# A change to a kernel

A Trainium2 kernel in raw Bass. Each change is traced through the code before it is run; then its result is given, and at the end why.

## The inputs

The reference program's inputs, by name, type and shape:

~~~text
x: float32 [512, 1024]
src: int32 [8192]
dst: int32 [8192]
L0_gnn_W_hh: float32 [2048, 1024]
L0_gnn_b_hh: float32 [1024]
L0_gnn_W_oo: float32 [2048, 1024]
L0_gnn_b_oo: float32 [1024]
L0_gnn_W_ho: float32 [2048, 1024]
L0_gnn_b_ho: float32 [1024]
L0_gnn_W_a: float32 [1024, 1]
L0_gnn_b_a: float32 [1]
L0_gnn_W_hn: float32 [2048, 1024]
L0_gnn_b_hn: float32 [1024]
L0_gnn_W_on: float32 [2048, 1024]
L0_gnn_b_on: float32 [1024]
L1_gnn_W: float32 [1024, 1024]
L1_gnn_b: float32 [1024]
~~~

## The kernel

This version passes the check below. Parts that the changes do not touch are left out, as marked.

~~~python
from contextlib import ExitStack
import concourse.bass as bass
from concourse import mybir
P = 128
FB = 512
ALU = mybir.AluOpType
ACT = mybir.ActivationFunctionType
AX = mybir.AxisListType
F32 = mybir.dt.float32
F32R = mybir.dt.float32r
U16 = mybir.dt.uint16
BF16 = mybir.dt.bfloat16
FP16 = mybir.dt.float16
I32 = mybir.dt.int32
U32 = mybir.dt.uint32
E_HH, E_OO = 256, 1280
NH = 128
EPS = 1e-5
TINY = 1e-30
BIG = 1e30
def gnn_kernel(nc, x, src, dst, W_hh, b_hh, W_oo, b_oo, W_ho, b_ho, W_a, b_a,
               W_hn, b_hn, W_on, b_on, W1t, b1, out):
    N, D = x.shape
    E = src.shape[0]
    NM = N // P
    KT = D // P
    NN = D // FB
    ET = E // P
    T_HH, T_OO = E_HH // P, E_OO // P
    T_HO = ET - T_HH - T_OO
    EARLY = T_HH + T_OO
    assert NM == 4 and KT == 8 and NN == 2 and N == FB and NH == P
    with ExitStack() as ctx:
        def sem(name):
            return ctx.enter_context(nc.semaphore(name))
        BASE = 16512
        assert BASE >= nc.sbuf_base
        at = {}
        def sb(name, shape, dt, size=None, over=None, shift=0):
            width = mybir.dt.size(dt)
            for n in shape[1:]:
                width *= n
            if over is None:
                off = at.get("end", BASE)
                at["end"] = off + -(-(size or width) // 32) * 32
            else:
                off = at[over] + shift
            at[name] = off
            return nc.alloc_sbuf_tensor_at(name, shape, dt, offset=off)
        actT_h = sb("actT_h", [P, KT, N], F32R)
        actT_l = sb("actT_l", [P, KT, N], F32R)
# ... lines 52 to 54 left out
        RAW = 8
        raw = sb("raw", [P, RAW, FB], F32)
        GB = 8
# ... lines 58 to 60 left out
        OS = 4
        G, TC = 8, 7
# ... lines 63 to 70 left out
        zeros_r = sb("zeros_r", [P, N], BF16)
        rows_i = sb("rows_i", [ET, 2, P], I32, over="logit_d")
        rows_f = sb("rows_f", [ET, 3, P], F32, over="logit_d", shift=8 * P)
        span = sb("span", [ET, 2], F32)
        span_b = sb("span_b", [ET, 2], F32)
        base = sb("base", [ET, 1], F32)
        code = sb("code", [ET, 1], F32)
        GROUPS = {g: -(-ET // g) for g in (G, TC)}
# ... lines 79 to 82 left out
        if at["end"] - at["pow8"] < 4 * N // 2:
            at["end"] = at["pow8"] + 4 * N // 2
        newton = sb("newton", [P, N // 2], F32, over="pow8")
        pack_i = {g: sb(f"pack{g}_i", [1, GROUPS[g]], I32) for g in (G, TC)}
        node_f = sb("node_f", [P, ET, 3], F32)
        tabl_f = sb("tabl_f", [P, ET, 2], F32, over="logit_d", shift=20 * P)
        tabl_i = sb("tabl_i", [P, ET, 2], U32)
        lg = sb("lg", [P, ET], F32)
# ... lines 91 to 98 left out
        mx = sb("mx", [P, NM], F32)
        nmx = sb("nmx", [P, NM], F32)
        den3 = sb("den3", [P, NM, 3], F32)
        den = sb("den", [P, NM], F32)
        rden = sb("rden", [P, NM], F32)
        rowid = sb("rowid", [P, NM], F32)
        ones = sb("ones", [P, 1], F32)
        minus = sb("minus", [P, 1], F32)
        var_e = sb("var_e", [P, NM], F32)
        rs_in = sb("rs_in", [P, NM], F32)
        rs_root = sb("rs_root", [P, NM], F32)
        rs_t = sb("rs_t", [P, NM], F32)
        dinv = sb("dinv", [P, NM], F32)
        wrow = sb("wrow", [P, NM], F32)
        assert at["end"] <= nc.sbuf_usable_end
        hrow_h = sb("hrow_h", [P, NM, D], F32R, over="gath")
        hrow_l = sb("hrow_l", [P, NM, D], F32R, over="gath", shift=4 * NM * D)
        attT_h = sb("attT_h", [P, NM, N], F32R, over="logit_d", shift=4 * NM * N)
        attT_l = sb("attT_l", [P, NM, N], F32R, over="logit_d", shift=8 * NM * N)
        mask_b = [sb("mask_ho", [P, NM, N], BF16, over="logit_d", shift=4 * (2 * NM * N + 2 * N)),
                  sb("mask_oo", [P, NM, N], BF16, over="bias2", shift=4 * D),
                  sb("mask_hh", [P, NM, N], BF16, over="bias2")]
        adj = sb("adj", [P, NM, N], F32, over="stage")
        adj_h = sb("adj_h", [P, NM, N], F32R, over="logit_d")
        adj_l = sb("adj_l", [P, NM, N], F32R, over="count_d")
        ps = ctx.enter_context(nc.psum_tensor("ps", [P, 8, FB], F32))
        tab_a = nc.dram_tensor("tab_a", [3 * N, D], F32).ap()
        tab_b = nc.dram_tensor("tab_b", [3 * N, D], F32).ap()
        top_d = nc.dram_tensor("top_d", [N, D], F32).ap()
        s_x = [sem(f"x_loaded{m}") for m in range(NM)]
        s_idx = sem("edges_loaded")
        s_const = sem("consts_loaded")
        s_bias = sem("bias_loaded")
        s_raw = [sem(f"raw_loaded{i}") for i in range(RAW)]
        s_high = sem("w_high_ready")
        s_low = sem("w_low_ready")
        s_slot = sem("w_slots_free")
        s_bank = sem("table_banks_done")
        s_copied = sem("table_banks_free")
        s_st = [sem(f"stage_stored{i}") for i in range(4)]
        s_topl = [sem(f"top_loaded{m}") for m in range(NM)]
        s_mask = sem("masks_ready")
        s_part = sem("onehot_parts_ready")
        s_pool = sem("pool_chain")
        s_gconst = sem("consts_made")
        s_v = sem("vector_chain")
        s_rsin = sem("rsqrt_input")
        s_root = sem("square_roots")
        s_h = sem("h_rows")
        s_norm = sem("h_normed")
        s_tp = sem("transposed_banks")
        s_th = sem("transposed_high")
        s_tl = sem("transposed_low")
        s_idxT = sem("edges_transposed")
        s_spanok = sem("edge_blocks_ready")
        s_idxok = sem("edges_ready")
        s_ga = [sem(f"gathered_src{i}") for i in range(GB)]
        s_g = [sem(f"gathered{i}") for i in range(GB)]
        s_cdone = sem("counts_ready")
        s_ccopy = sem("counts_copied")
        s_edge = sem("gather_slots_free")
        s_sum = sem("edge_rows_summed")
        s_oh = sem("onehots_ready")
        s_ohu = sem("onehot_slots_free")
        s_seed = sem("inverse_seeds")
# ... lines 164 to 173 left out
        s_updbank = sem("last_update_banks")
        s_lastbank = sem("last_output_banks")
        s_bsum = sem("update_summed")
        s_adj = sem("adj_ready")
        s_adjs = sem("adj_split")
        s_deg = sem("deg_banks")
        s_dinv = sem("dinv_ready")
        s_out = sem("out_rows")
        s_outst = [sem(f"out_stored{i}") for i in range(2 * NM)]
        def passes(hi, lo, mh, ml):
            return ((hi, mh), (hi, ml), (lo, mh))
        block = ctx.enter_context(nc.Block())
        KINDS = ((W_ho, b_ho), (W_oo, b_oo), (W_hh, b_hh))
        TILES = (T_HO, T_OO, T_HH)
        CH_EDGE = 3 * 2 * NN
        hn, on = (W_hn, (0,)), (W_on, (1, 2, 3))
        NODE = [[(w, r, n, ms) for (w, ms), n in order]
                for r, order in ((0, ((on, 0), (hn, 0), (hn, 1), (on, 1))), (D, ((hn, 0), (hn, 1), (on, 0), (on, 1))))]
        PLAIN = [q for q in range(T_HO + T_OO) if q % 2]
        USES = [(q, e) for q in range(ET) for e in ((0, 1) if q in PLAIN else (0,))]
        USE = {u: c for c, u in enumerate(USES)}
        ADDED = {q: sum(1 for p in range(q + 1) if p not in PLAIN and USE[p, 0] % GB == USE[q, 0] % GB) for q in range(ET)}
        TP_H = KT
        TP_ATT = TP_H + NM
        TP_Z = TP_ATT + KT
        @block.sync
        def _(sp):
            for m in range(NM):
                sp.dma_start(gath[:, m, :], x[m * P:(m + 1) * P, :]).then_inc(s_x[m], 16)
            def load(w, row, n, q, k):
                sp.wait_ge(s_low, q * KT + k + 1)
                sp.dma_start(raw[:, k % RAW, :], w[bass.ds(row + k * P, P), n * FB:(n + 1) * FB]).then_inc(s_raw[k % RAW], 16)
            for t, (w, _) in enumerate(KINDS):
                with sp.Fori(0, 2) as half:
                    for n in range(NN):
                        for k in range(KT):
                            load(w, half * D, n, (half * NN + n) + t * 2 * NN, k)
            q = CH_EDGE
            for w, row, n in [c[:3] for c in NODE[0] + NODE[1]] + [(W1t, 0, n) for n in range(NN)]:
                for k in range(KT):
                    load(w, row, n, q, k)
                q += 1
            for n in range(NN):
                for m in range(NM):
                    i = n * NM + m
                    sp.wait_ge(s_out, i + 1)
                    sp.dma_start(out[m * P:(m + 1) * P, n * FB:(n + 1) * FB], topsum[:, m, n * FB:(n + 1) * FB]).then_inc(s_outst[i], 16)
            for i in range(2 * NM):
                sp.wait_ge(s_outst[i], 16)
        @block.gpsimd
        def _(pool):
            nc.gpsimd.iota(iota_f[:, :], [[1, N]], base=0, channel_multiplier=0,
                           allow_small_or_imprecise_dtypes=True).then_inc(s_gconst, 1)
            nc.gpsimd.memset(zeros_r[:, :], 0.0).then_inc(s_gconst, 1)
            nc.gpsimd.memset(ident[:, :], 0.0).then_inc(s_pool, 1)
            pool.wait_ge(s_pool, 1)
# ... lines 230 to 244 left out
            def bias(place, b):
                pool.dma_start(bias2[:, place, :], b.rearrange("(a d) -> a d", a=1).partition_broadcast(P)).then_inc(s_bias, 16)
# ... lines 247 to 249 left out
            def slot_free(c):
                if c >= GB:
                    pool.wait_ge(s_edge, GB + USES[c - GB][0] + 1)
            def gather_src(q, kinds):
                c = USE[q, 0]
                slot_free(c)
                pool.indirect_dma_start(out=gath[:, c % GB, :], out_offset=None, in_=tab_a[0:kinds * N, :],
                                        in_offset=bass.IndirectOffsetOnAxis(ap=tabl_i[:, q, 0:1], axis=0)).then_inc(s_ga[c % GB], 16)
            def gather_dst(q, kinds):
                c = USE[q, 1]
                slot_free(c)
                pool.indirect_dma_start(out=gath[:, c % GB, :], out_offset=None, in_=tab_b[0:kinds * N, :],
                                        in_offset=bass.IndirectOffsetOnAxis(ap=tabl_i[:, q, 1:2], axis=0)).then_inc(s_ga[c % GB], 16)
            def gather_add(q, kinds):
                c = USE[q, 0]
                pool.wait_ge(s_ga[c % GB], c // GB * 16 + 16)
                pool.indirect_dma_start(out=gath[:, c % GB, :], out_offset=None, in_=tab_b[0:kinds * N, :],
                                        in_offset=bass.IndirectOffsetOnAxis(ap=tabl_i[:, q, 1:2], axis=0),
                                        compute_op=ALU.add).then_inc(s_g[c % GB], 16)
            def tables_landed(kinds):
                for i in range(4):
                    pool.wait_ge(s_st[i], 64 * kinds)
            def kinds_of(q):
                return 1 if q < T_HO else 2 if q < T_HO + T_OO else 3
            LAG = 2
            FIRST = 5
# ... lines 276 to 298 left out
            for i in range(4):
                pool.wait_ge(s_st[i], 16 * (CH_EDGE + 2))
            bias(0, b_hn)
            bias(1, b_on)
# ... lines 303 to 308 left out
            bias(0, b1)
        def chunk_done(eng, q):
            eng.wait_ge(s_slot, KT + q * KT + KT)
        def bank_done(eng, q, m):
            if m < NM - 1:
                eng.wait_ge(s_bank, q * (NM - 1) + m + 1)
            else:
                chunk_done(eng, q)
        FIRST_COUNTS = 2
        LAST_COUNTS = FIRST_COUNTS + ET // (2 * KT) - 1
        SUM_AT = {(6 + i, k): i * TC + k for i in range(6) for k in range(TC)}
# ... lines 320 to 325 left out
        EARLIER = 12
        EDGE_AT = {divmod(c * KT + k - EARLIER, KT): q for (c, k), q in SUM_AT.items() if q < ET - 2} | {(14, 0): ET - 2, (14, 1): ET - 1}
        ONEHOT_AT = {divmod(c * KT + k - 1, KT): q for (c, k), q in SUM_AT.items() if q < ET - 2} | {(14, 6): ET - 2, (14, 7): ET - 1}
        SPLIT_AT = {}
# ... lines 330 to 337 left out
        LAST_OF_KIND = (T_HO - 1, T_HO + T_OO - 1, ET - 1)
        SEED_AT = dict(zip([divmod(6 * KT + i, KT) for i in range(18)], [(f, j) for f in range(3) for j in range(6)]))
        def is_a(q):
            return q // NN % 2 == 0
        @block.scalar
        def _(act):
# ... lines 344 to 349 left out
            def root(i):
                act.wait_ge(s_rsin, i + 1)
                nc.scalar.activation(rs_root[:, :], rs_in[:, :], ACT.Sqrt).then_inc(s_root, 1)
# ... lines 353 to 356 left out
            def high(dst, b, count):
                act.wait_ge(s_tp, count)
                nc.scalar.copy(dst, ps[:, b, :]).then_inc(s_th, 1)
            for k in range(KT):
                high(actT_h[:, k, :], k, k + 1)
            def round_w(q, k):
                act.wait_ge(s_raw[k % RAW], (q * (KT // RAW) + k // RAW) * 16 + 16)
                act.wait_ge(s_slot, q * KT + k + 1)
                nc.scalar.copy(ring_h[:, k, :], raw[:, k % RAW, :]).then_inc(s_high, 1)
            def counts(t):
                act.wait_ge(s_cdone, t + 1)
                nc.scalar.copy(count_d[:, t, :, :], ps[:, 0:NM, :]).then_inc(s_ccopy, 1)
            def table(q, m):
                n, r = q % NN, q // 4 * N + m * P
                return (tab_a if is_a(q) else tab_b)[r:r + P, n * FB:(n + 1) * FB]
            def copy_a(q):
                for m in range(NM):
                    bank_done(act, q, m)
                    if q:
                        act.wait_ge(s_st[m], q * 16)
                    nc.scalar.copy(stage[:, m, :], ps[:, NM + m, :]).then_inc(s_copied, 1)
                    act.wait_ge(s_copied, NM + q * NM + m + 1)
                    act.dma_start(table(q, m), stage[:, m, :]).then_inc(s_st[m], 16)
            def store_b(q):
                for m in range(NM):
                    act.wait_ge(s_copied, NM + q * NM + m + 1)
                    act.dma_start(table(q, m), stage[:, m, :]).then_inc(s_st[m], 16)
            top_at = [0]
            def copy_top(c):
                chunk_done(act, CH_EDGE + c)
                for m in NODE[0][c][3]:
                    i = top_at[0]
                    top_at[0] += 1
                    n = NODE[0][c][2]
                    act.wait_ge(s_st[i % 4], 16 * (CH_EDGE + i // 4))
                    nc.scalar.copy(stage[:, i % 4, :], ps[:, NM + m, :]).then_inc(s_copied, 1)
                    act.wait_ge(s_copied, NM + CH_EDGE * NM + i + 1)
                    act.dma_start(top_d[m * P:(m + 1) * P, n * FB:(n + 1) * FB], stage[:, i % 4, :]).then_inc(s_st[i % 4], 16)
            def logit_parts(q):
                act.wait_ge(s_oh, ET + q + 1)
                s = SLOT[q]
                for i in (1, 2, 0):
                    ins = nc.scalar.mul(onehot[:, s, 1 + i, :], onehot[:, s, 1, :], lgs[:, i, q:q + 1])
                ins.then_inc(s_part, 1)
            def rounds(p, end):
                for i in range(p, end):
                    round_w(i // KT, i % KT)
            def seed(f, j):
                t, h = divmod(j, 2)
                place = logit_d[:, t, 2 * h:2 * h + 2, :]
                if f == 0:
                    nc.scalar.activation(place, count_d[:, t, 2 * h:2 * h + 2, :], ACT.Relu, bias=minus[:, :]).then_inc(s_seed, 1)
                else:
                    act.wait_ge(s_seed, (f - 1) * 6 + j + 1)
                    if f == 1:
                        nc.scalar.activation(place, place, ACT.Ln, bias=ones[:, :]).then_inc(s_seed, 1)
                    else:
                        nc.scalar.activation(place, place, ACT.Exp, scale=-1.0).then_inc(s_seed, 1)
            AHEAD = 2
            def edge_chunk(q):
                for k in range(KT):
                    if q * KT + k + AHEAD < (CH_EDGE + 4) * KT:
                        rounds(q * KT + k + AHEAD, q * KT + k + AHEAD + 1)
                    if (q, k) in SUM_AT:
                        logit_parts(SUM_AT[q, k])
                    if (q, k) in SEED_AT:
                        seed(*SEED_AT[q, k])
                    if k == 2 and q:
                        if q > CH_EDGE:
                            copy_top(q - 1 - CH_EDGE)
                        elif is_a(q - 1):
                            copy_a(q - 1)
                    if k == 4 and 0 < q <= CH_EDGE and not is_a(q - 1):
                        store_b(q - 1)
                    if (q, k) == (LAST_COUNTS, 3):
                        counts(0)
                    if (q, k) == (LAST_COUNTS, 7):
                        counts(1)
                        counts(2)
            rounds(0, AHEAD)
            for q in range(CH_EDGE + 4):
                edge_chunk(q)
            q = CH_EDGE + 4
            act.wait_ge(s_edge, ET + GB)
            for m in range(NM):
# ... lines 442 to 454 left out
            for k in range(KT):
                if k == 3:
                    root(1)
                if k < 4:
                    round_w(q, k)
                high(actT_h[:, k, :], k, TP_ATT + k + 1)
            rounds(q * KT + 4, (q + 1) * KT)
            act.wait_ge(s_adj, 1)
# ... lines 463 to 474 left out
        def _(pe):
# ... lines 476 to 478 left out
            def codes(g, size):
                return nc.values_load_multi_w_load_instructions(
                    pack_i[size][0:1, bass.ds(g, 1)], engines=[mybir.EngineType.PE], min_val=0, max_val=8 ** size - 1,
                    skip_runtime_bounds_check_because="the codes are packed on the chip, 3 bits each")[1][0]
            def accumulate(code, t, s, parts):
                lo = code >> (3 * t)
                def block(j):
                    for i in range(parts):
                        mm = nc.tensor.matmul(ps[:, bass.ds((lo + j) & 3, 1), :].rearrange("p a n -> p (a n)"),
                                              onehot[:, s, 1 + i, j * P:(j + 1) * P], onehot[:, s, 0, :],
                                              start=False, stop=False, skip_group_check=True)
                    return mm
                with pe.If((lo & 4) > 0):
                    for j in range(1, NM):
                        block(j)
                block(0).then_inc(s_ohu, 1)
            def open_banks():
                for b in range(NM):
                    nc.tensor.matmul(ps[:, b, :], zeros_r[:, 0:P], zeros_r[:, :], start=True, stop=False, skip_group_check=True)
            def open_masked(t):
                pe.wait_ge(s_mask, t + 1)
                for b in range(NM):
                    nc.tensor.matmul(ps[:, b, :], ident_b[:, :], mask_b[t][:, b, :], start=True, stop=False, skip_group_check=True)
            def close_banks(done):
                for b in range(NM):
                    mm = nc.tensor.matmul(ps[:, b, :], zeros_r[:, 0:P], zeros_r[:, :], start=False, stop=True, skip_group_check=True)
                mm.then_inc(done, 1)
            pe.wait_ge(s_h, NM)
            for k in range(KT):
                for m in range(NM):
                    mm = nc.tensor.transpose(ps[:, k, m * P:(m + 1) * P], hrow[:, m, k * P:(k + 1) * P], ident[:, :])
                mm.then_inc(s_tp, 1)
            pe.wait_ge(s_tl, TP_H)
            def product(b, pairs):
                for i, (w, v) in enumerate(pairs):
                    mm = nc.tensor.matmul(ps[:, b, :], w, v, start=(i == 0), stop=(i == len(pairs) - 1))
                return mm
            def chunk(q, first, ms, bank_free=None, before=None, after=None, counted=False):
                for k in range(KT):
                    if before:
                        before(k)
                    pe.wait_ge(s_low, RAW + q * KT + k + 1)
                    for m in ms:
                        if k == 0 and bank_free:
                            bank_free(m)
                        for i, (w, v) in enumerate(passes(actT_h[:, k, m * P:(m + 1) * P], actT_l[:, k, m * P:(m + 1) * P],
                                                          ring_h[:, k, :], ring_l[:, k, :])):
                            mm = nc.tensor.matmul(ps[:, first + m, :], w, v, start=(k == 0 and i == 0),
                                                  stop=(k == KT - 1 and i == 2))
                        if counted and k == KT - 1 and m < NM - 1:
                            mm.then_inc(s_bank, 1)
                    mm.then_inc(s_slot, 1)
                    if after:
                        after(k)
            def edge_chunk(q, before=None, after=None):
                chunk(q, NM, range(NM), lambda m: pe.wait_ge(s_copied, q * NM + m + 1), before, after, counted=True)
            reg = [None]
            def count_tiles(g0, k):
                if k % 4 == 0:
                    reg[0] = codes(g0 + k // 4, G)
                for j in range(2):
                    t = 2 * k + j
                    pe.wait_ge(s_oh, g0 * G + t + 1)
                    accumulate(reg[0], t % G, t % OS, 1)
            def last_counts(k):
                for j in range(2):
                    t = 2 * k + j
                    q = ET - 2 * G + t
                    if q == T_HO or q == T_HO + T_OO:
                        kind = 1 if q == T_HO else 2
                        pe.wait_ge(s_ccopy, kind)
                        open_banks()
# ... lines 551 to 556 left out
            def add_logits(q, place, s):
                pe.wait_ge(s_part, q + 1)
                accumulate(reg[0], place, s, 3)
            def uniform_sums(i, k):
                if k == 0:
                    reg[0] = codes(i, TC)
                if k < TC:
                    add_logits(i * TC + k, k, k % OS)
            def last_sums(c, k):
                q = SUM_AT.get((c, k))
                if q is None:
                    return
                if q in (T_HO, T_HO + T_OO):
                    t = 1 if q == T_HO else 2
                    pe.wait_ge(s_kfree, NM * t)
                    open_masked(t)
                if q % TC == 0 or (c, k) == (12, 0) or q in (T_HO, T_HO + T_OO):
                    reg[0] = codes(q // TC, TC)
                add_logits(q, q % TC, SLOT[q])
                if q in LAST_OF_KIND:
                    close_banks(s_kind)
            edge_chunk(0)
            pe.wait_ge(s_idxT, 1)
            for j in range(3):
                nc.tensor.transpose(ps[:, 0, j * ET:(j + 1) * ET], rows_f[:, j, :], ident[0:ET, 0:ET])
            nc.tensor.transpose(ps[0:1, 1, 0:ET], code[:, :], ident[0:ET, 0:ET]).then_inc(s_idxT, 1)
            edge_chunk(1)
            pe.wait_ge(s_spanok, 1)
            open_banks()
            with pe.Fori(0, 3) as c:
                edge_chunk(c + FIRST_COUNTS, after=lambda k: count_tiles(c * 2, k))
            edge_chunk(LAST_COUNTS, after=last_counts)
            pe.wait_ge(s_ccopy, 3)
            open_masked(0)
            with pe.Fori(0, 6) as i:
                edge_chunk(i + 6, before=lambda k: uniform_sums(i, k))
            q = CH_EDGE
            base = NM + NM * CH_EDGE
            waits = (NM * CH_EDGE + 1, None, base + 4, None)
            for c, (_, _, _, ms) in enumerate(NODE[0]):
                free = None
                if waits[c]:
                    free = lambda m: pe.wait_ge(s_copied, waits[c] + (m if c == 0 else 0))
                chunk(q + c, NM, ms, free, before=lambda k: last_sums(q + c, k))
            pe.wait_ge(s_kfree, 3 * NM)
            q += 4
            for m in range(NM):
                pe.wait_ge(s_att, m + 1)
                for k in range(NM):
                    mm = nc.tensor.transpose(ps[:, k, m * P:(m + 1) * P], logit_d[:, 0, m, k * P:(k + 1) * P], ident[:, :])
                    if m == NM - 1:
                        mm.then_inc(s_tp, 1)
            pe.wait_ge(s_tl, TP_ATT)
            pe.wait_ge(s_hr_l, NM)
            for f in range(KT):
                if f == 1:
                    pe.wait_ge(s_copied, base + 8)
                if f == 3:
                    pe.wait_ge(s_adj, 1)
                    for m in range(NM):
                        for k in range(NM):
                            mm = nc.tensor.matmul(ps[:, 6, m:m + 1], adj[:, k, m * P:(m + 1) * P], ones[:, :], start=(k == 0), stop=(k == NM - 1))
                    mm.then_inc(s_deg, 1)
                if f == 6:
                    pe.wait_ge(s_dinv, 1)
                    for m in range(NM):
                        for k in range(NM):
                            mm = nc.tensor.matmul(ps[:, 7, m:m + 1], adj[:, k, m * P:(m + 1) * P], dinv[:, k:k + 1], start=(k == 0), stop=(k == NM - 1))
                    mm.then_inc(s_deg, 1)
                if f == 7:
                    pe.wait_ge(s_dinv, 2)
                c = slice(f * P, (f + 1) * P)
                product(f, [p for k in range(NM) for p in passes(hrow_h[:, k, c], hrow_l[:, k, c], attT_h[:, k, :], attT_l[:, k, :])]
                        ).then_inc(s_tp, 1)
            pe.wait_ge(s_tl, TP_Z)
            for c, (_, _, n, ms) in enumerate(NODE[1][:3]):
                chunk(q + c, n * NM, ms)
            q += 3
            for m in NODE[1][3][3]:
                for k in range(KT):
                    pe.wait_ge(s_low, RAW + q * KT + k + 1)
                    for i, (w, v) in enumerate(passes(actT_h[:, k, m * P:(m + 1) * P], actT_l[:, k, m * P:(m + 1) * P],
                                                      ring_h[:, k, :], ring_l[:, k, :])):
                        mm = nc.tensor.matmul(ps[:, NM + m, :], w, v, start=(k == 0 and i == 0), stop=(k == KT - 1 and i == 2))
                    if m == NM - 1:
                        mm.then_inc(s_slot, 1)
                    elif k == KT - 1:
                        mm.then_inc(s_updbank, 1)
            q += 1
            pe.wait_ge(s_bsum, 8)
            pe.wait_ge(s_adjs, 2)
            for k in range(NM):
                pe.wait_ge(s_hr_l, NM + k + 1)
                for f in range(NM):
                    c = slice(f * P, (f + 1) * P)
                    for i, (w, v) in enumerate(passes(hrow_h[:, k, c], hrow_l[:, k, c], adj_h[:, k, :], adj_l[:, k, :])):
                        mm = nc.tensor.matmul(ps[:, f, :], w, v, start=(k == 0 and i == 0), stop=(k == NM - 1 and i == 2))
                    if k == NM - 1:
                        mm.then_inc(s_tp, 1)
            for f in range(NM, KT):
                c = slice(f * P, (f + 1) * P)
                product(f, [p for k in range(NM) for p in passes(hrow_h[:, k, c], hrow_l[:, k, c], adj_h[:, k, :], adj_l[:, k, :])]
                        ).then_inc(s_tp, 1)
            pe.wait_ge(s_tl, TP_Z + KT)
            chunk(q, 0, range(NM))
            for m in range(NM):
                pe.wait_ge(s_out, m + 1)
                for k in range(KT):
                    pe.wait_ge(s_low, RAW + (q + 1) * KT + k + 1)
                    for i, (w, v) in enumerate(passes(actT_h[:, k, m * P:(m + 1) * P], actT_l[:, k, m * P:(m + 1) * P],
                                                      ring_h[:, k, :], ring_l[:, k, :])):
                        mm = nc.tensor.matmul(ps[:, m, :], w, v, start=(k == 0 and i == 0), stop=(k == KT - 1 and i == 2))
                mm.then_inc(s_lastbank, 1)
        @block.vector
        def _(dve):
            dve.sem_inc(s_low, RAW)
            dve.sem_inc(s_copied, NM)
            dve.sem_inc(s_edge, GB)
            chain = [0]
            def step(ins):
                chain[0] += 1
                ins.then_inc(s_v, 1)
                dve.wait_ge(s_v, chain[0])
            f32 = lambda ap: ap.bitcast(F32)
            def count_onehots(q, s):
                dve.wait_ge(s_ohu, q + 1)
                nc.vector.tensor_scalar(onehot[:, s, 0, :], iota_f[:, :], node_f[:, q, 0:1], None, ALU.is_equal)
                nc.vector.tensor_scalar(onehot[:, s, 1, :], iota_f[:, :], node_f[:, q, 2:3], None, ALU.is_equal).then_inc(s_oh, 1)
            roots = [0]
            def rsqrt(out, val):
                roots[0] += 1
                nc.vector.tensor_copy(rs_in[:, :], val).then_inc(s_rsin, 1)
                dve.wait_ge(s_rsin, roots[0])
                dve.wait_ge(s_root, roots[0])
                step(nc.vector.reciprocal(out, rs_root[:, :]))
                step(nc.vector.tensor_tensor(rs_t[:, :], out, out, ALU.mult))
                step(nc.vector.tensor_tensor(rs_t[:, :], rs_t[:, :], rs_in[:, :], ALU.mult))
                step(nc.vector.tensor_scalar(rs_t[:, :], rs_t[:, :], -0.5, 1.5, ALU.mult, ALU.add))
                return nc.vector.tensor_tensor(out, out, rs_t[:, :], ALU.mult)
            def row_stats(m, row):
                for i in range(2):
                    ins = nc.vector.bn_stats(stats[:, m, i, :], row[:, i * FB:(i + 1) * FB])
                step(ins)
                step(nc.vector.bn_aggr(mv[:, m, :], stats[:, m, :, :].rearrange("p a b -> p (a b)")))
            def row_scales():
                step(nc.vector.tensor_scalar(var_e[:, :], mv[:, :, 1], EPS, None, ALU.add))
                step(rsqrt(rstd[:, :], var_e[:, :]))
            def norm(m, src_row, dst_row):
                return nc.vector.tensor_scalar(dst_row, src_row, mv[:, m, 0:1], rstd[:, m:m + 1], ALU.subtract, ALU.mult)
            for m in range(NM):
                dve.wait_ge(s_x[m], 16)
                row_stats(m, gath[:, m, :])
            row_scales()
            for m in range(NM):
                norm(m, gath[:, m, :], hrow[:, m, :]).then_inc(s_norm, 1)
            def low(dst, high, b, count):
                dve.wait_ge(s_th, count)
                nc.vector.tensor_tensor(dst, ps[:, b, :], f32(high), ALU.subtract).then_inc(s_tl, 1)
            for k in range(KT):
                low(actT_l[:, k, :], actT_h[:, k, :], k, k + 1)
            def low_w(q, k):
                dve.wait_ge(s_high, q * KT + k + 1)
                nc.vector.tensor_tensor(ring_l[:, k, :], raw[:, k % RAW, :], f32(ring_h[:, k, :]), ALU.subtract).then_inc(s_low, 1)
            def copy_b(q):
                dve.wait_ge(s_bias, 32 if q < 8 else 48)
                for m in range(NM):
                    bank_done(dve, q, m)
                    dve.wait_ge(s_st[m], q * 16)
                    nc.vector.tensor_tensor(stage[:, m, :], ps[:, NM + m, :], bias2[:, q // 4 % 2, q % NN * FB:(q % NN + 1) * FB],
                                            ALU.add).then_inc(s_copied, 1)
            sums = [0]
            def edge(q):
                c = USE[q, 0]
                if q in PLAIN:
                    d = USE[q, 1]
                    dve.wait_ge(s_ga[c % GB], c // GB * 16 + 16)
                    dve.wait_ge(s_ga[d % GB], d // GB * 16 + 16)
                    nc.vector.tensor_tensor(gath[:, c % GB, :], gath[:, c % GB, :], gath[:, d % GB, :], ALU.add).then_inc(s_sum, 1)
                    sums[0] += 1
                    dve.wait_ge(s_sum, sums[0])
                else:
                    dve.wait_ge(s_g[c % GB], ADDED[q] * 16)
                nc.vector.scalar_tensor_tensor(out=gath[:, c % GB, :], in0=gath[:, c % GB, :], scalar=0.0, in1=wa_b[:, :],
                                               op0=ALU.max, op1=ALU.mult, accum_out=lg[:, q:q + 1]).then_inc(s_edge, 1)
            def split_logits(a, b):
                dve.wait_ge(s_edge, GB + b)
                step(nc.vector.tensor_scalar(lgr[:, a:b], lg[:, a:b], ba[:, 0:1], None, ALU.add))
                for i in range(3):
                    step(nc.vector.tensor_copy(lgp[:, i, a:b], lgr[:, a:b]))
                    if i < 2:
                        step(nc.vector.tensor_tensor(lgr[:, a:b], lgr[:, a:b], lgp[:, i, a:b], ALU.subtract))
                step(nc.vector.tensor_copy(lgs[:, :, a:b], lgp[:, :, a:b]))
            def logit_onehots(q):
                dve.wait_ge(s_ohu, SLOT_FREE[q])
                for j, e in ((0, 0), (1, 2)):
                    ins = nc.vector.tensor_scalar(onehot[:, SLOT[q], j, :], iota_f[:, :], node_f[:, q, e:e + 1], None, ALU.is_equal)
                ins.then_inc(s_oh, 1)
            def inverse_counts(t, k):
                dve.wait_ge(s_seed, 12 + t * 2 + k // 2 + 1)
                for h in range(2):
                    c = slice(h * N // 2, (h + 1) * N // 2)
                    step(nc.vector.scalar_tensor_tensor(out=newton[:, :], in0=count_d[:, t, k, c], scalar=1.0, in1=logit_d[:, t, k, c],
                                                        op0=ALU.max, op1=ALU.mult))
                    step(nc.vector.scalar_tensor_tensor(out=logit_d[:, t, k, c], in0=newton[:, :], scalar=2.0, in1=logit_d[:, t, k, c],
                                                        op0=ALU.subtract, op1=ALU.mult))
            def make_mask(t):
                dve.wait_ge(s_ccopy, t + 1)
                nc.vector.tensor_scalar(mask_b[t][:, :, :], count_d[:, t, :, :], 0.0, -BIG, ALU.is_equal, ALU.mult).then_inc(s_mask, 1)
            def copy_kind(t):
                dve.wait_ge(s_kind, t + 1)
                for k in range(NM):
                    nc.vector.tensor_tensor_reduce(out=logit_d[:, t, k, :], in0=ps[:, k, :], in1=logit_d[:, t, k, :],
                                                   scale=-1.0, scalar=-BIG, op0=ALU.mult, op1=ALU.max,
                                                   accum_out=mx3[:, t, k:k + 1]).then_inc(s_kfree, 1)
# ... lines 771 to 778 left out
            for b in range(2, NM):
                step(nc.vector.scalar_tensor_tensor(out=span_b[:, :], in0=span[:, :], scalar=float(b * P),
                                                    in1=span_b[:, :], op0=ALU.is_ge, op1=ALU.add))
            step(nc.vector.tensor_scalar(base[:, :], span_b[:, 0:1], float(P), None, ALU.mult))
            step(nc.vector.tensor_tensor(code[:, :], span_b[:, 1:2], span_b[:, 0:1], ALU.is_gt))
            nc.vector.scalar_tensor_tensor(out=code[:, :], in0=code[:, :], scalar=4.0, in1=span_b[:, 0:1], op0=ALU.mult, op1=ALU.add)
            nc.vector.tensor_scalar(rows_f[:, 2, :], rows_f[:, 1, :], base[:, 0:1], None, ALU.subtract).then_inc(s_idxT, 1)
            for k in range(KT // 2, KT):
# ... lines 787 to 789 left out
            dve.wait_ge(s_idxT, 2)
            step(nc.vector.tensor_copy(code_row[:, 0:ET], ps[0:1, 1, 0:ET]))
            for g, n in GROUPS.items():
                step(nc.vector.tensor_tensor(code_w[:, 0:g * n].rearrange("p (n t) -> p n t", t=g),
                                             code_row[:, 0:g * n].rearrange("p (n t) -> p n t", t=g),
                                             pow8[:, 0:g, 0:n].rearrange("p t n -> p n t"), ALU.mult))
                step(nc.vector.tensor_reduce(pack_f[:, 0:n], code_w[:, 0:g * n].rearrange("p (n t) -> p n t", t=g), AX.X, ALU.add))
                step(nc.vector.tensor_copy(pack_i[g][:, :], pack_f[:, 0:n]))
            nc.vector.tensor_copy(node_f[:, :, :].rearrange("p t j -> p j t"),
                                  ps[:, 0, 0:3 * ET].rearrange("p (j t) -> p j t", j=3)).then_inc(s_spanok, 1)
            dve.wait_ge(s_spanok, 1)
            for a, b, t in ((0, T_HO, 0), (T_HO, T_HO + T_OO, 1), (T_HO + T_OO, ET, 2)):
                step(nc.vector.tensor_scalar(tabl_f[:, a:b, :], node_f[:, a:b, 0:2], float(t * N), None, ALU.add))
            nc.vector.tensor_copy(tabl_i[:, :, :], tabl_f[:, :, :]).then_inc(s_idxok, 1)
            for k in range(KT // 2, KT):
                low_w(1, k)
            MASK_AT = {(LAST_COUNTS, 6): 0, (9, 5): 1, (12, 5): 2}
            INVERSE_AT = dict(zip([(c, k) for c in range(8, 11) for k in (1, 3, 5, 7)],
                                  [(t, k) for t in range(3) for k in range(NM)]))
            dve.wait_ge(s_const, 32)
            low_w(2, 0)
            for q in range(2, CH_EDGE + 4):
                for k in range(KT):
                    q1, k1 = divmod(q * KT + k + 1, KT)
                    if q1 < CH_EDGE + 4:
                        low_w(q1, k1)
                    if k == (0 if q <= LAST_COUNTS else 2) and q <= CH_EDGE and not is_a(q - 1):
                        copy_b(q - 1)
                    if q <= LAST_COUNTS:
                        for t in (2 * k, 2 * k + 1):
                            count_onehots((q - FIRST_COUNTS) * 2 * KT + t, t % OS)
                    if (q, k) in INVERSE_AT:
                        inverse_counts(*INVERSE_AT[q, k])
                    if (q, k) in MASK_AT:
                        make_mask(MASK_AT[q, k])
                    if (q, k) in ((13, 2), (15, 2)):
                        copy_kind(q - 13)
                    if (q, k) in EDGE_AT:
                        edge(EDGE_AT[q, k])
                    if (q, k) in SPLIT_AT:
                        split_logits(*SPLIT_AT[q, k])
                    if (q, k) in ONEHOT_AT:
                        logit_onehots(ONEHOT_AT[q, k])
                    if (q, k) == (14, 7):
# ... lines 834 to 837 left out
            nc.vector.tensor_scalar(nmx[:, :], mx[:, :], -1.0, None, ALU.mult).then_inc(s_mx, 1)
            q = CH_EDGE + 4
            def rows_low(m):
                dve.wait_ge(s_hr_h, m + 1)
                nc.vector.tensor_tensor(hrow_l[:, m, :], hrow[:, m, :], f32(hrow_h[:, m, :]), ALU.subtract).then_inc(s_hr_l, 1)
            rows_low(0)
            rows_low(1)
            for k in range(NM):
                for t in range(3):
                    dve.wait_ge(s_exp, 3 * k + t + 1)
                    ins = nc.vector.tensor_tensor_reduce(out=logit_d[:, t, k, :], in0=logit_d[:, t, k, :], in1=count_d[:, t, k, :],
                                                         scale=1.0, scalar=TINY if t == 0 else 0.0, op0=ALU.mult, op1=ALU.add,
                                                         accum_out=den3[:, k, t:t + 1])
                step(ins)
                nc.vector.tensor_tensor(logit_d[:, 0, k, :], logit_d[:, 0, k, :], logit_d[:, 1, k, :], ALU.add)
                step(nc.vector.tensor_reduce(den[:, k:k + 1], den3[:, k, :], AX.X, ALU.add))
                nc.vector.reciprocal(rden[:, k:k + 1], den[:, k:k + 1])
                nc.vector.tensor_tensor(logit_d[:, 0, k, :], logit_d[:, 0, k, :], logit_d[:, 2, k, :], ALU.add).then_inc(s_rden, 1)
            rows_low(2)
            rows_low(3)
            for k in range(NM):
                low(attT_l[:, k, :], attT_h[:, k, :], k, TP_H + k + 1)
            for i in range(4):
                dve.wait_ge(s_st[i], 16 * (CH_EDGE + 2))
            step(nc.vector.tensor_tensor(adj[:, :, :], count_d[:, 0, :, :], count_d[:, 1, :, :], ALU.add))
            step(nc.vector.tensor_tensor(adj[:, :, :], adj[:, :, :], count_d[:, 2, :, :], ALU.add))
# ... lines 864 to 867 left out
            for k in range(KT):
                if k == 3:
                    dve.wait_ge(s_deg, 1)
                    rsqrt(dinv[:, :], ps[:, 6, 0:NM]).then_inc(s_dinv, 1)
                if k == 6:
                    dve.wait_ge(s_deg, 2)
                    nc.vector.tensor_copy(wrow[:, :], ps[:, 7, 0:NM]).then_inc(s_dinv, 1)
                low(actT_l[:, k, :], actT_h[:, k, :], k, TP_ATT + k + 1)
                if k < 4:
# ... lines 877 to 879 left out
            def update(c):
                _, _, n, ms = NODE[1][c]
                h = slice(n * FB, (n + 1) * FB)
                for j, m in enumerate(ms):
                    if c == 3 and m < NM - 1:
                        dve.wait_ge(s_updbank, j + 1)
                    else:
                        chunk_done(dve, q + c)
                    nc.vector.tensor_tensor(topsum[:, m, h], topsum[:, m, h], ps[:, n * NM + m, :], ALU.add).then_inc(s_bsum, 1)
                    bsums[0] += 1
                    dve.wait_ge(s_bsum, bsums[0])
# ... lines 891 to 897 left out
            for k in range(KT):
# ... lines 899 to 902 left out
                if k == 4:
                    for m in range(NM):
                        dve.wait_ge(s_topl[m], 16)
                        dve.wait_ge(s_bias, 16 * 5)
                        nc.vector.tensor_tensor(topsum[:, m, :], topsum[:, m, :], bias2[:, 0 if m == 0 else 1, :], ALU.add).then_inc(s_top, 1)
                    dve.wait_ge(s_top, NM)
            update(0)
# ... lines 910 to 919 left out
            def norm_h2(m):
                norm(m, hrow[:, m, :], topsum[:, m, :]).then_inc(s_norm, 1)
# ... lines 922 to 935 left out
            def outputs(n):
                c = slice(n * FB, (n + 1) * FB)
                if n == 0:
                    chunk_done(dve, q)
                for m in range(NM):
                    if n:
                        dve.wait_ge(s_lastbank, m + 1)
                    step(nc.vector.scalar_tensor_tensor(out=topsum[:, m, c], in0=bias2[:, 0, c], scalar=wrow[:, m:m + 1],
                                                        in1=ps[:, m, :], op0=ALU.mult, op1=ALU.add))
                    nc.vector.scalar_tensor_tensor(out=topsum[:, m, c], in0=topsum[:, m, c], scalar=dinv[:, m:m + 1],
                                                   in1=hrow[:, m, c], op0=ALU.mult, op1=ALU.add).then_inc(s_out, 1)
            outputs(0)
            outputs(1)
_INS = ['x', 'src', 'dst', 'L0_gnn_W_hh', 'L0_gnn_b_hh', 'L0_gnn_W_oo', 'L0_gnn_b_oo', 'L0_gnn_W_ho', 'L0_gnn_b_ho',
        'L0_gnn_W_a', 'L0_gnn_b_a', 'L0_gnn_W_hn', 'L0_gnn_b_hn', 'L0_gnn_W_on', 'L0_gnn_b_on', 'L1_gnn_W', 'L1_gnn_b']
def kernel(**inputs):
# ... lines 952 to 957 left out
    for name in _INS:
        a = _np.ascontiguousarray(inputs[name].T if name == "L1_gnn_W" else inputs[name])
        arrays[f"in_{name}_dram"] = a
        args.append(nc.dram_tensor(f"in_{name}_dram", a.shape, _mybir.dt.from_np(a.dtype), kind="ExternalInput").ap())
    out = nc.dram_tensor("out_dram", inputs['x'].shape, _mybir.dt.float32, kind="ExternalOutput").ap()
# ... lines 963 to 966 left out
~~~

## The check

Each version is built for the chip and then run in the instruction-level simulator with its race detector on. The run must end, and the outputs must be finite and agree with the reference within bounds. A version can fail by a data race, a semaphore race, a deadlock, NaN or inf, wrong values, a read of memory that it has not written, or a refusal by the build. The simulator fills memory that was never written with NaN and refuses most reads of bytes that still belong to an earlier tile.

## Change 1, to the kernel above

~~~diff
--- before.py
+++ after.py
@@ -111,6 +111,7 @@
         dinv = sb("dinv", [P, NM], F32)
         wrow = sb("wrow", [P, NM], F32)
         assert at["end"] <= nc.sbuf_usable_end
+        actT = sb("actT", [P, KT, N], F32, over="actT_l")
         hrow_h = sb("hrow_h", [P, NM, D], F32R, over="gath")
         hrow_l = sb("hrow_l", [P, NM, D], F32R, over="gath", shift=4 * NM * D)
         attT_h = sb("attT_h", [P, NM, N], F32R, over="logit_d", shift=4 * NM * N)
@@ -145,6 +146,7 @@
         s_rsin = sem("rsqrt_input")
         s_root = sem("square_roots")
         s_h = sem("h_rows")
+        s_whole = sem("h_whole")
         s_norm = sem("h_normed")
         s_tp = sem("transposed_banks")
         s_th = sem("transposed_high")
@@ -186,6 +188,9 @@
         KINDS = ((W_ho, b_ho), (W_oo, b_oo), (W_hh, b_hh))
         TILES = (T_HO, T_OO, T_HH)
         CH_EDGE = 3 * 2 * NN
+        CH_NODE = CH_EDGE + 4
+        def nth_split(q):
+            return q - 4
         hn, on = (W_hn, (0,)), (W_on, (1, 2, 3))
         NODE = [[(w, r, n, ms) for (w, ms), n in order]
                 for r, order in ((0, ((on, 0), (hn, 0), (hn, 1), (on, 1))), (D, ((hn, 0), (hn, 1), (on, 0), (on, 1))))]
@@ -201,16 +206,22 @@
             for m in range(NM):
                 sp.dma_start(gath[:, m, :], x[m * P:(m + 1) * P, :]).then_inc(s_x[m], 16)
             def load(w, row, n, q, k):
-                sp.wait_ge(s_low, q * KT + k + 1)
                 sp.dma_start(raw[:, k % RAW, :], w[bass.ds(row + k * P, P), n * FB:(n + 1) * FB]).then_inc(s_raw[k % RAW], 16)
             for t, (w, _) in enumerate(KINDS):
                 with sp.Fori(0, 2) as half:
                     for n in range(NN):
                         for k in range(KT):
+                            sp.wait_ge(s_low, ((half * NN + n) + t * 2 * NN) * KT + k + 1)
                             load(w, half * D, n, (half * NN + n) + t * 2 * NN, k)
             q = CH_EDGE
             for w, row, n in [c[:3] for c in NODE[0] + NODE[1]] + [(W1t, 0, n) for n in range(NN)]:
                 for k in range(KT):
+                    if q == CH_EDGE:
+                        sp.wait_ge(s_low, q * KT + k + 1)
+                    elif q <= CH_NODE:
+                        sp.wait_ge(s_slot, KT + (q - 1) * KT + k + 1)
+                    else:
+                        sp.wait_ge(s_low, nth_split(q) * KT + k + 1)
                     load(w, row, n, q, k)
                 q += 1
             for n in range(NN):
@@ -415,7 +426,7 @@
             AHEAD = 2
             def edge_chunk(q):
                 for k in range(KT):
-                    if q * KT + k + AHEAD < (CH_EDGE + 4) * KT:
+                    if q * KT + k + AHEAD < CH_EDGE * KT:
                         rounds(q * KT + k + AHEAD, q * KT + k + AHEAD + 1)
                     if (q, k) in SUM_AT:
                         logit_parts(SUM_AT[q, k])
@@ -517,7 +528,7 @@
                 for k in range(KT):
                     if before:
                         before(k)
-                    pe.wait_ge(s_low, RAW + q * KT + k + 1)
+                    pe.wait_ge(s_low, RAW + (q if counted else nth_split(q)) * KT + k + 1)
                     for m in ms:
                         if k == 0 and bank_free:
                             bank_free(m)
@@ -532,6 +543,16 @@
                         after(k)
             def edge_chunk(q, before=None, after=None):
                 chunk(q, NM, range(NM), lambda m: pe.wait_ge(s_copied, q * NM + m + 1), before, after, counted=True)
+            def node_chunk(q, ms, bank_free, before):
+                for k in range(KT):
+                    before(k)
+                    pe.wait_ge(s_raw[k], 16 * q + 16)
+                    pe.wait_ge(s_whole, k + 1)
+                    for m in ms:
+                        if k == 0 and bank_free:
+                            bank_free(m)
+                        mm = nc.tensor.matmul(ps[:, NM + m, :], actT[:, k, m * P:(m + 1) * P], raw[:, k, :], start=(k == 0), stop=(k == KT - 1))
+                    mm.then_inc(s_slot, 1)
             reg = [None]
             def count_tiles(g0, k):
                 if k % 4 == 0:
@@ -597,7 +618,7 @@
                 free = None
                 if waits[c]:
                     free = lambda m: pe.wait_ge(s_copied, waits[c] + (m if c == 0 else 0))
-                chunk(q + c, NM, ms, free, before=lambda k: last_sums(q + c, k))
+                node_chunk(q + c, ms, free, before=lambda k: last_sums(q + c, k))
             pe.wait_ge(s_kfree, 3 * NM)
             q += 4
             for m in range(NM):
@@ -634,7 +655,7 @@
             q += 3
             for m in NODE[1][3][3]:
                 for k in range(KT):
-                    pe.wait_ge(s_low, RAW + q * KT + k + 1)
+                    pe.wait_ge(s_low, RAW + nth_split(q) * KT + k + 1)
                     for i, (w, v) in enumerate(passes(actT_h[:, k, m * P:(m + 1) * P], actT_l[:, k, m * P:(m + 1) * P],
                                                       ring_h[:, k, :], ring_l[:, k, :])):
                         mm = nc.tensor.matmul(ps[:, NM + m, :], w, v, start=(k == 0 and i == 0), stop=(k == KT - 1 and i == 2))
@@ -662,7 +683,7 @@
             for m in range(NM):
                 pe.wait_ge(s_out, m + 1)
                 for k in range(KT):
-                    pe.wait_ge(s_low, RAW + (q + 1) * KT + k + 1)
+                    pe.wait_ge(s_low, RAW + nth_split(q + 1) * KT + k + 1)
                     for i, (w, v) in enumerate(passes(actT_h[:, k, m * P:(m + 1) * P], actT_l[:, k, m * P:(m + 1) * P],
                                                       ring_h[:, k, :], ring_l[:, k, :])):
                         mm = nc.tensor.matmul(ps[:, m, :], w, v, start=(k == 0 and i == 0), stop=(k == KT - 1 and i == 2))
@@ -715,7 +736,7 @@
             for k in range(KT):
                 low(actT_l[:, k, :], actT_h[:, k, :], k, k + 1)
             def low_w(q, k):
-                dve.wait_ge(s_high, q * KT + k + 1)
+                dve.wait_ge(s_high, (q if q < CH_EDGE else nth_split(q)) * KT + k + 1)
                 nc.vector.tensor_tensor(ring_l[:, k, :], raw[:, k % RAW, :], f32(ring_h[:, k, :]), ALU.subtract).then_inc(s_low, 1)
             def copy_b(q):
                 dve.wait_ge(s_bias, 32 if q < 8 else 48)
@@ -811,8 +832,13 @@
             for q in range(2, CH_EDGE + 4):
                 for k in range(KT):
                     q1, k1 = divmod(q * KT + k + 1, KT)
-                    if q1 < CH_EDGE + 4:
+                    if q1 < CH_EDGE:
                         low_w(q1, k1)
+                    j = (q - CH_EDGE + 1) * KT + k - 2
+                    if 0 <= j < KT:
+                        chunk_done(dve, CH_EDGE - 2)
+                        dve.wait_ge(s_slot, KT + (CH_EDGE - 1) * KT + j + 1)
+                        nc.vector.tensor_tensor(actT[:, j, :], f32(actT_h[:, j, :]), f32(actT_l[:, j, :]), ALU.add).then_inc(s_whole, 1)
                     if k == (0 if q <= LAST_COUNTS else 2) and q <= CH_EDGE and not is_a(q - 1):
                         copy_b(q - 1)
                     if q <= LAST_COUNTS:
~~~

### Trace

1. The diff, in order.
- `actT`: F32 [P, KT, N], laid over `actT_l`.
- `s_whole`: new semaphore.
- `CH_NODE` = 16 and `nth_split(q)` = q - 4.
- Sync loads: the wait moves out of `load`. Chunks up to 12 wait on `s_low`, 13 to 16 on `s_slot`, later ones on `s_low` with the renumbered count.
- Scalar: the rounding ahead stops at chunk 12.
- Tensor `chunk`: the `s_low` count is renumbered when not `counted`.
- `node_chunk`: a new F32 product of `actT` and `raw` into banks 4 to 7.
- NODE[0] now uses `node_chunk`; two other `s_low` waits are renumbered.
- Vector `low_w`: renumbered `s_high` count. The main loop drops `low_w` from chunk 12 and gains the block that writes `actT`.

2. Sync loads. Does each load find its raw slot free?
- Chunk 12, k=0 waits `s_low` >= 97. The seed is 8, chunks 0 to 10 give 88, and chunk 11's first split gives 97.
- Chunk 13, k=0 waits `s_slot` >= 8 + 96 + 1 = 105, which is chunk 12's k=0 product.
- Chunk 16, k=7 waits 8 + 120 + 8 = 136, the end of chunk 15.
- Chunk 17, k=0 waits `s_low` >= 13*8 + 1 = 105. The total after twelve split chunks is 104, so this is chunk 16's first split.
- The last, chunk 21, k=7, waits 17*8 + 8 = 144 = 8 + 17*8, chunk 20's last split.
Every slot is released by its last reader.

3. Scalar rounding. `q * KT + k + AHEAD < CH_EDGE * KT` ends with index 95, so `s_high` stops at 96. Chunk 16's `round_w` waits `s_raw[k]` >= 272, the 17th load, and `s_slot` >= 129 + k, chunk 15's k. It raises `s_high` to 97 and on. `low_w(16, 0)` waits 12*8 + 1 = 97. The numbering agrees. The later vector calls lie in partly omitted lines, so only the formula can be checked.

4. The `s_low` waits of the tensor engine. Chunk 16, k=0 waits 8 + 96 + 1 = 105, and chunk 20 waits 8 + 128 + 1 = 137 at k=0. These match seed plus splits. The edge chunks keep the old count because `counted=True` picks `q`, which also keeps the loop register out of `nth_split`.

5. Operands of `node_chunk`. Both are F32 in SBUF, [128, 128] stationary and [128, 512] moving. The output is one 2 KiB bank, and `start` falls on k == 0 only. Chunk 12 waits `s_raw[k]` >= 208, the 13th load of that slot; chunk 15 waits 256. The next load into the slot waits for this product, so the count cannot run on early. `bank_free` keeps the former counts for copied banks.

6. The bytes of `actT`. Is `actT_l[:, j, :]` still read when the sum overwrites it? The loop has j = (q - 11) * 8 + k - 2, so (11, 2) gives j=0, (11, 7) gives j=5, (12, 0) gives j=6 and (12, 1) gives j=7. The wait is `s_slot` >= 8 + 88 + j + 1 = 97 + j, which is chunk 11's increment at k=j, the last product to read that slice of `actT_l`. The memory order is sound, and `s_whole` >= k + 1 orders the sum before its reader. Rewriting `actT_l` for the attention result depends on `s_tp` counts from products placed after the node chunks. The Trainium skill's TensorE page states that MATMULs start and complete in program order, so that write follows the node reads.

7. The neighbours of the added block on the vector queue. At (11, 2) the order is:
- `low_w(11, 3)`;
- `chunk_done(dve, CH_EDGE - 2)`, which is `s_slot` >= 8 + 80 + 8 = 96;
- `dve.wait_ge(s_slot, KT + (CH_EDGE - 1) * KT + j + 1)`, which is >= 97;
- the sum for j=0;
- then `if k == (0 if q <= LAST_COUNTS else 2) and q <= CH_EDGE and not is_a(q - 1): copy_b(q - 1)`.
`LAST_COUNTS` is 5, since the three-trip loop covers chunks 2 to 4. So k == 2 is the copy point for chunk 11. `is_a(10)` tests 10 // 2 % 2 = 1, which is false, so `copy_b(10)` belongs here, behind the new wait.

8. Can the tensor engine raise `s_slot` to 97 before `copy_b(10)`? Chunk 11 is the i=5 trip of `edge_chunk(i + 6, ...)`. At k == 0 it calls `pe.wait_ge(s_copied, q * NM + m + 1)`, which is >= 45 for m=0 and >= 48 for m=3, before the products into banks 4 to 7. The slot increment for k=0 follows all four m.
- `s_copied` is seeded with 4.
- Chunks 0 to 9 add 4 each, giving 44.
- The 45th count is the copy of chunk 10's first bank. Only `copy_b(10)` makes it, on the vector engine.
- Scalar copies cannot supply it: `copy_a(9)` would need `is_a(9)`, and 9 // 2 % 2 = 0 makes chunk 9 an A chunk already inside the 44. The next, `copy_top(0)`, first waits for chunk 12. Chunk 11 is a B chunk.
So the tensor engine stands at `s_copied` = 44 needing 45.

9. Could `s_slot` be higher than assumed? Its seed is in lines left out, but `chunk_done` waits `KT + q * KT + KT`, and `round_w(0, k)` needs up to 8 before any product, which fixes the seed at 8. After chunk 10 the value is 8 + 88 = 96. The vector wait for 96 passes and the wait for 97 does not. A larger seed would let `chunk_done` pass before the chunk ended in the passing version.

10. Does another engine break the cycle? The vector queue is strict FIFO by the Trainium skill's TensorE page on queue depths, and the wait stands ahead of the copy in its stream. `store_b(10)` on scalar waits for the same copies. Scalar's roundings for chunk 11 touch only `s_high`. Sync has no `s_slot` or `s_copied` increment. Nothing else raises either count.

11. Weighing. Counts, operands and overwrite order hold elsewhere on the printed lines. At (11, 2) the vector engine waits for chunk 11's first product, while that product waits for the vector engine's own copy of chunk 10, which comes later in its stream. This depends on no timing and occurs on every schedule, before any node chunk runs. The forecast is a deadlock.

Verdict before the run: it deadlocks (chance of passing: 2 in 100).

### Result

The version deadlocked.

~~~text
DeadlockException: Deadlock detected!
simulate(): machine quiescent with 15 timeline(s) still parked — deadlock:
  Core 0: DVE waits for PE, PE waits for ACT, ACT waits for DVE.
  The program has branches, so an instruction said to be still to come may never run.
  Core 0: DVE is stuck at I-8427 (TensorTensor, kernel.py:841): w_slots_free (Sem117) is 96 and must be >= 97. PE I-4732 (Matmult, kernel.py:537) adds 1 on each pass of its loop, and PE is stuck in that loop at I-4712; 79 more instructions would add to it.
  Core 0: PE is stuck at I-4712 (Matmult, kernel.py:537): table_banks_free (Sem119) is 44 and must be >= 45. ACT I-2093 (TensorCopy, kernel.py:403) would add 1
~~~

## Trying a fix

Steps 7 and 8 found it: the DVE wait at 96 of 97 is the added j=0 wait, and the PE wait at 44 of 45 needs `copy_b(10)` behind it; the ACT copy named comes later. The copy must precede that wait.

~~~diff
--- before.py
+++ after.py
@@ -835,4 +835,6 @@
                     if q1 < CH_EDGE:
                         low_w(q1, k1)
+                    if k == (0 if q <= LAST_COUNTS else 2) and q <= CH_EDGE and not is_a(q - 1):
+                        copy_b(q - 1)
                     j = (q - CH_EDGE + 1) * KT + k - 2
                     if 0 <= j < KT:
@@ -840,6 +842,4 @@
                         dve.wait_ge(s_slot, KT + (CH_EDGE - 1) * KT + j + 1)
                         nc.vector.tensor_tensor(actT[:, j, :], f32(actT_h[:, j, :]), f32(actT_l[:, j, :]), ALU.add).then_inc(s_whole, 1)
-                    if k == (0 if q <= LAST_COUNTS else 2) and q <= CH_EDGE and not is_a(q - 1):
-                        copy_b(q - 1)
                     if q <= LAST_COUNTS:
                         for t in (2 * k, 2 * k + 1):
~~~

`copy_b(10)` needs only chunk 10 and chunk 9's stores, so it raises `s_copied` to 48 before DVE waits for 97. Later sums wait for products whose splits and one-hots DVE made in earlier steps; j=7 at (12, 1) still precedes `copy_b(11)`. No count changes. The remaining risk is a fault that the deadlock hid in the node chunks, such as a renumbered count in omitted lines. A pass is likely. Chance of passing: 85 in 100.

The patched version passed the check.

The run confirms that with `copy_b(10)` ahead of the wait the cycle is gone, and that the rest of the change passes; the patched version was not run on a chip. It cures the fault and gives up nothing of the change. The forecast's "needs only" is false: `dve.wait_ge(s_bias, 32 if q < 8 else 48)` asks for 48 too. `chunk_done(dve, CH_EDGE - 2)` stays, redundant beside the higher wait behind it.

## Why change 1 failed

The rule comes from the code: a wait must not precede, in one engine's stream, the instruction its own increment depends on. Before the change, the printed vector loop had at this point no wait on chunk 11's products, so `copy_b(10)` could free the banks that chunk 11 needs. The semaphore cycle would hang a chip too (not run).

The trace in hindsight. Steps 7 and 8 decided it, and they hold. The message confirms the `s_slot` seed of 8, which step 9 inferred because its line is left out. Step 10 listed `store_b(10)` but not ACT's likely earlier block in `logit_parts(38)` at (11, 3), whose onehot the vector engine makes after the blocked wait; the cycle through DVE and PE stands without ACT. The passing run of the patched version supports the counts and overwrite order of steps 2 to 6, in the simulator only.

To carry over. When a wait for another engine's progress is added to an engine's stream, list the instructions that follow it there and check that none supplies an increment which that progress needs, directly or through further engines. Here that increment was the bank-free count of `copy_b(10)`.
